# A change to a kernel

A Trainium2 kernel in raw Bass. Each change is traced through the code before it is run; then its result is given, and at the end why.

## The inputs

From the reference program:

~~~python
kernel_name = 'mk_adj_resnorm_d4_adj_r2_2a14a9'
~~~

The reference program's inputs, by name, type and shape:

~~~text
x: float32 [16, 512, 64]
adj: float32 [16, 512, 512]
nodemask: bool [16, 512]
L0_gnn_W1: float32 [64, 128]
L0_gnn_b1: float32 [128]
L0_gnn_W2: float32 [128, 64]
L0_gnn_b2: float32 [64]
L1_gnn_kernel: float32 [64, 64]
L2_gnn_gamma: float32 [64]
L2_gnn_beta: float32 [64]
L2_gnn_W: float32 [64, 64]
L2_gnn_b: float32 [64]
L3_gnn_W1: float32 [64, 64]
L3_gnn_b1: float32 [64]
L3_gnn_W2: float32 [64, 64]
L3_gnn_b2: float32 [64]
L3_gnn_W_ih: float32 [192, 64]
L3_gnn_b_ih: float32 [192]
L3_gnn_W_hh: float32 [192, 64]
L3_gnn_b_hh: float32 [192]
~~~

## The kernel

This version passes the check below. Parts that the changes do not touch are left out, as marked.

~~~python
from contextlib import ExitStack
import concourse.bass as bass
from concourse import mybir
ALU = mybir.AluOpType
ACT = mybir.ActivationFunctionType
DT = mybir.dt
F32, F16, BF16, U16, I16, I32, U8 = DT.float32, DT.float16, DT.bfloat16, DT.uint16, DT.int16, DT.int32, DT.uint8
B, N, C, H = 16, 512, 64, 128
P = 128
NT = N // P
PAIRS = B // 2
G = 16
SPAN = N // G
WORD = 16
NH = N // WORD
K = 6
TRIM, KEEP = 10, 2
QW = (0.25, 0.5, 0.25)
EPS = 1e-5
SLOTS = 4
CW = 8
GROUPS = C // 8
STEEP = 64.0
TAUS = 3
MASKS = NT - 1
FIRST, TAG = 0x7F80, 0x7C
DEEP = 4
HOT = 3
BEFORE, PER_STEP = 10, 7
UNITS = K * GROUPS
TURNS = K + K // 2
def comparators(n):
    p = n // 2
    while p:
        q, r, d = n // 2, 0, p
        while True:
            yield p, r, d
            if q == p:
                break
            d, q, r = q - p, q // 2, p
        p //= 2
def sides(t, p, r, d):
    m = sum(1 for i in range(r, N, 2 * p) if i + p + d <= N)
    low = t[:, :, 0:2 * p * m].rearrange("q a (m t w) -> q a m t w", t=2, w=p)[:, :, :, r // p, :]
    if r:
        high = t[:, :, r + d:r + d + 2 * p * m].rearrange("q a (m t w) -> q a m t w", t=2, w=p)[:, :, :, 0, :]
    else:
        high = t[:, :, 0:2 * p * m].rearrange("q a (m t w) -> q a m t w", t=2, w=p)[:, :, :, 1, :]
    return low, high, m
def staying(t, p, d):
    m = (d + p) // (2 * p)
    blocks = t.rearrange("q a (m t w) -> q a m t w", t=2, w=p)
    return blocks[:, :, 0:m, 0, :], blocks[:, :, N // (2 * p) - m:, 1, :]
def wait(eng, sem, value):
    if not isinstance(value, int) or value > 0:
        eng.wait_ge(sem, value)
def hold(eng, sem, value, passed):
    eng.wait_ge(sem, value)
    eng.sem_inc(passed, 1)
def half(g, h):
    return [(q, g * SLOTS + q, g) for q in range(h * SLOTS // 2, (h + 1) * SLOTS // 2)]
def build(nc, x_in, adj_in, mask_in, w0a, b0a, w0b, b0b, k1, gamma, beta, w2, b2,
          w3a, b3a, w3b, b3b, w_ih, b_ih, w_hh, b_hh, out):
    ctx = ExitStack()
    with ctx:
        def sb(name, shape, dt):
            return ctx.enter_context(nc.sbuf_tensor(name, shape, dt))
        def sem(name):
            return ctx.enter_context(nc.semaphore(name))
        parts_d = nc.dram_tensor("parts_d", [3, B, C, N], BF16, kind="Internal").ap()
        adjt_d = nc.dram_tensor("adjt_d", [B, P, NT, N], BF16, kind="Internal").ap()
# ... lines 72 to 94 left out
        with ExitStack() as bank_ctx:
            ring = [bank_ctx.enter_context(nc.psum_tensor(f"ring{i}", [P, 512], F32)) for i in range(2)]
            bcast = bank_ctx.enter_context(nc.psum_tensor("bcast", [P, 3, 512], F32))
            rows = [bank_ctx.enter_context(nc.psum_tensor(f"rows{i}", [P, 512], F32)) for i in range(2)]
            found_bank = bank_ctx.enter_context(nc.psum_tensor("found_bank", [P, 512], F32))
        nb_sum = nv_sum = ring[1][:, 0:NT]
        bank = [ctx.enter_context(nc.psum_tensor(f"bank{i}", [P, 2, 512], F32)) for i in range(SLOTS)]
        sort_ctx = ExitStack()
        with sort_ctx:
            def ss(name, shape, dt):
                return sort_ctx.enter_context(nc.sbuf_tensor(name, shape, dt))
# ... lines 106 to 123 left out
        def sb(name, shape, dt):
            return first_ctx.enter_context(nc.sbuf_tensor(name, shape, dt))
        upper = sb("upper", [P, N], BF16)
        group_id = sb("group_id", [P, G, C], F16)
        first_tag = sb("first_tag", [P, G, C], BF16)
        group_tag = sb("group_tag", [P, G, C], U16)
        one_u = sb("one_u", [P, C], U16)
        sel_a = sb("sel_a", [P, C * 32], F16)
        eq_bias = sb("eq_bias", [P, 1], F32)
        sel_b = sb("sel_b", [P, P * 16], BF16)
        iota_p = sb("iota_p", [P, 1], I32)
        iota_m = sb("iota_m", [P, 2], I32)
        iota_a = sb("iota_a", [P, 1], F32)
        iota_b = sb("iota_b", [P, 1], F32)
        sum16 = sb("sum16", [P, 8], F32)
        sum_to = sb("sum_to", [P, GROUPS, C], F32)
        ones_b = sb("ones_b", [P, 1], BF16)
        below = sb("below", [P, 2, TAUS, G * C], BF16)
        table = sb("table", [P, 3, 2 * GROUPS, C], BF16)
# ... lines 143 to 167 left out
        own = words[:, 0, :].bitcast(BF16).rearrange("p (g c) -> p g c", g=G)
        picked = sb("picked", [P, 4, TAUS, G * C], U16)
        result = sb("result", [P, 4, NT, TAUS, C], U16)
        pool12 = picked[:, :, :, :].rearrange("p w k n -> p (w k n)")
        idx_at = 9 * NT * TAUS * C
        idx = pool12[:, idx_at:idx_at + 2 * NT * K * C].bitcast(F16).rearrange("p (t k d c) -> p t k d c", t=NT, k=K, d=2)
        idx_b = pool12[:, idx_at + 2 * NT * K * C:idx_at + 3 * NT * K * C].bitcast(BF16).rearrange("p (t n) -> p t n", t=NT)
        idx_t = sb("idx_t", [P, K, N], F16)
        idx_bt = sb("idx_bt", [P, 3, N], BF16)
        near = sb("near", [P, DEEP, N], BF16)
        hot = sb("hot", [P, HOT, 2, N], BF16)
        prod = sb("prod", [P, DEEP, N], F32)
        x_now = sb("x_now", [P, NT, C], F32)
        agg = sb("agg", [P, NT, C], F32)
        hid_t = sb("hid_t", [P, N], F32)
        sum_t = sb("sum_t", [P, N], F32)
        feat_t = sum_t[0:C, :]
        pre = sb("pre", [P, NT, C], F32)
        scaled = sb("scaled", [P, NT, C], F32)
# ... lines 187 to 191 left out
        sb = outer
        def slots(name, shape, dt):
            return [sb(f"{name}{i}", shape, dt) for i in range(SLOTS)]
# ... lines 195 to 209 left out
        bn_mom = sb("bn_mom", [C, 2], F32)
        bn_s = sb("bn_s", [C, 4], F32)
        w2f_s = sb("w2f_s", [C + 1, C], F32)
        root = sb("root", [P, B, NT], F32)
        inv_root = sb("inv_root", [P, B, NT], F32)
        last_mom = sb("last_mom", [P, 2, B, NT], F32)
        last_dev = sb("last_dev", [P, B, NT], F32)
        names = """x_loaded w_loaded const cdone xT_ps xT_ev step_done stay_done swap_ready swap_used parts_ready
            parts_out rank_ready rankT_ps rankT_ev mask_ready mT_ps adj_loaded adjb_ready adjT_ps adjT_ev adj_out
            neighT_ready nb_ps middle_ready apart_ready cnt_ps drop_ready rs_ps kept_ready nv_ps nv_read member_ready cw_ps cw_ev
            tile_read limit_ready mask_made mask_used idx_ready idxT_ps idxT_ev table_in adjl_in bc_ps place_ps
            near_ready hot_ready row_ps prod_ready found_ps x_copied nb_read sum_ps sum_ev x1T_ps x1T_ev h_ps h_ev y_ps z_ready
            sd_ready x1_ready tr_ps split_ready g_ps dve_chain out_done sp_passed pe_passed w23_ready wT_ps
            l1_done bT_ps bn_read bn_var bn_dev bn_shift b2f_ps w2f_ready roots2 cur_ready xt_ps xt_ev lin_ps
            cut_ready agg_ps var_ready dev_ready x3_ready ht_ps ht_ev m1_ps m1_ev m2_ps cut2_ready msg_ps msg_ev
            gate_ps rz_ready cand_ready new_ready graph_done last_var last_dev_ready tile_done""".split()
        S = {n: sem(n) for n in names}
        adjs_in = [sem(f"adjs_in{q}") for q in range(SLOTS)]
        block = ctx.enter_context(nc.Block())
        flat = "p a b -> p (a b)"
        nb, en, f1, f2, s1, s2 = (small[:, n, :] for n in range(6))
        def xb(b):
            return x_all[:, :, b, :]
        @block.sync
        def _(sp):
            for t in range(0, NT, 2):
                sp.dma_start(x_all[:, t], x_in.rearrange("b (t p) c -> t p b c", p=P)[t]).then_inc(S["x_loaded"], 16)
            for dst, src in ((w0a_s[0:C, :], w0a), (w0a_s[C:2 * C, :], w0a), (b0a_s[:, :], b0a.rearrange("(h o) -> h o", o=1)), (w0b_s[:, :], w0b),
                             (b0b_s[:, :], b0b.rearrange("(o c) -> o c", o=1)), (k1_s[:, :], k1), (mask_u[:, :], mask_in),
# ... lines 239 to 245 left out
                             (whh_s[C:C + 1, :], b_hh.rearrange("(o c) -> o c", o=1))):
                sp.dma_start(dst, src).then_inc(S["w_loaded"], 16)
            for s in range(3):
                sp.wait_ge(S["parts_ready"], s + 1)
                for h in range(2):
                    sp.dma_start(parts_d[s].rearrange("(a h) c n -> h c a n", h=2)[h], parts[C * h:C * h + C, s]).then_inc(S["parts_out"], 16)
            def load_adj(b):
                sp.dma_start(adj_f[:, :, :], adj_in[b].rearrange("(t p) n -> p t n", p=P)).then_inc(S["adj_loaded"], 16)
            sp.wait_ge(S["parts_out"], 96)
            load_adj(0)
            def body(b, look, d):
                if look is not None:
                    if not (isinstance(look, int) and look == 0):
                        hold(sp, S["row_ps"], look * UNITS, S["sp_passed"])
                    for q in range(4):
                        for s in range(3):
                            sp.dma_start(table[32 * q:32 * q + 32, s, :, 16 * q:16 * q + 16],
                                         parts_d[s, look].rearrange("(g q) (a e) -> q a g e", q=4, e=16)[q]).then_inc(S["table_in"], 16)
                if b is not None:
                    hold(sp, S["adjT_ev"], NT * b + NT, S["sp_passed"])
                    sp.dma_start(adjt_d[b], adj_t[:, :, :]).then_inc(S["adj_out"], 16)
                if d is not None:
                    if not (isinstance(d, int) and d == 0):
                        hold(sp, S["g_ps"], d * NT, S["sp_passed"])
                    hold(sp, S["adj_out"], 16 * d + 16, S["sp_passed"])
                    sp.dma_start(adj_l[:, :, :], adjt_d[d]).then_inc(S["adjl_in"], 16)
                if b is not None and not (isinstance(b, int) and b == B - 1):
                    hold(sp, S["mask_used"], NT * b + NT, S["sp_passed"])
                    load_adj(b + 1)
            body(0, None, None)
            sp.wait_ge(S["cdone"], 2)
            body(1, 0, None)
            with sp.Fori(2, B - 1) as b:
                body(b, b - 1, b - 2)
            body(B - 1, B - 2, B - 3)
            body(None, B - 1, B - 2)
            body(None, None, B - 1)
            sp.wait_ge(S["l1_done"], 1)
            with sp.Fori(0, B // SLOTS) as g0:
                b0 = g0 * SLOTS
                for q in range(SLOTS):
                    b = b0 + q
                    hold(sp, S["graph_done"], b + 1, S["sp_passed"])
                    sp.dma_start(adj_s[q][:, :, :], adjt_d[b]).then_inc(adjs_in[q], 16)
            for t in range(NT):
                sp.wait_ge(S["tile_done"], t + 1)
                sp.dma_start(out.rearrange("b (t p) c -> t p b c", p=P)[t], x_all[:, t]).then_inc(S["out_done"], 16)
            sp.wait_ge(S["out_done"], 64)
        @block.gpsimd
        def _(g):
            n = [0]
            def made(ins):
                ins.then_inc(S["const"], 1)
                n[0] += 1
            def here():
                g.wait_ge(S["const"], n[0])
# ... lines 302 to 312 left out
            here()
            g.drain().then_inc(S["cdone"], 1)
            g.wait_ge(S["parts_out"], 96)
            made(g.iota(iota_p[:, :], [[1, 1]], base=0, channel_multiplier=1))
            made(g.memset(upper[:, :], 1.0))
            sel_a2 = table[:, 0:2, :, :].bitcast(F16).rearrange("p s g c -> p (s g c)")
            made(g.iota(sel_a2, [[0, C], [1, 32]], base=-16, channel_multiplier=0, allow_small_or_imprecise_dtypes=True))
            made(g.memset(sel_a[:, :], 1.0))
            made(g.memset(sum_to[:, :, :], 0.0))
            made(g.memset(sel_b[:, :], 1.0))
            made(g.memset(sum16[:, :], 1.0))
            made(g.memset(ones_b[:, :], 1.0))
            made(g.memset(below[:, :, :, (G - 1) * C:], 1.0))
            made(g.memset(one_u[:, :], 1.0))
            made(g.memset(first_at[:, (G - 1) * C:], 0.0))
            made(g.iota(group_id[:, :, :], [[1, G], [0, C]], base=0, channel_multiplier=0, allow_small_or_imprecise_dtypes=True))
            made(g.iota(group_tag[:, :, :], [[1024, G], [0, C]], base=0, channel_multiplier=0, allow_small_or_imprecise_dtypes=True))
            here()
            made(g.affine_select(out=upper[:, :], in_=upper[:, :], compare_op=ALU.is_ge, fill=0.0, base=0,
                                 pattern=[[1, N]], channel_multiplier=-1))
            made(g.affine_select(out=sel_a2, in_=sel_a2, compare_op=ALU.is_ge, fill=0.0, base=0,
                                 pattern=[[1, C * 32]], channel_multiplier=-32))
            made(g.affine_select(out=sel_a[:, :], in_=sel_a[:, :], compare_op=ALU.is_ge, fill=0.0, base=C * 32,
                                 pattern=[[1, C * 32]], channel_multiplier=-32))
            made(g.affine_select(out=sel_b[:, :], in_=sel_b[:, :], compare_op=ALU.is_ge, fill=0.0, base=0,
                                 pattern=[[1, P * 16]], channel_multiplier=-16))
            made(g.affine_select(out=sum16[:, :], in_=sum16[:, :], compare_op=ALU.is_ge, fill=0.0, base=0,
                                 pattern=[[-16, 8]], channel_multiplier=1))
            here()
            made(g.affine_select(out=sel_a2, in_=sel_a2, compare_op=ALU.is_ge, fill=0.0, base=31,
                                 pattern=[[-1, C * 32]], channel_multiplier=32))
            made(g.affine_select(out=sel_a[:, :], in_=sel_a[:, :], compare_op=ALU.is_ge, fill=0.0, base=31 - C * 32,
                                 pattern=[[-1, C * 32]], channel_multiplier=32))
            made(g.affine_select(out=sel_b[:, :], in_=sel_b[:, :], compare_op=ALU.is_ge, fill=0.0, base=15,
                                 pattern=[[-1, P * 16]], channel_multiplier=16))
            made(g.affine_select(out=sum16[:, :], in_=sum16[:, :], compare_op=ALU.is_ge, fill=0.0, base=15,
                                 pattern=[[16, 8]], channel_multiplier=-1))
            here()
            made(g.tensor_tensor(sel_a[:, :], sel_a[:, :], sel_a2, ALU.add))
            for g8 in range(GROUPS):
                made(g.tensor_copy(sum_to[:, g8, 8 * g8:8 * g8 + 8], sum16[:, :]))
            here()
            made(g.memset(table[:, :, :, :], 0.0))
            here()
            g.drain().then_inc(S["cdone"], 1)
        @block.tensor
        def _(pe):
# ... lines 360 to 379 left out
            def turn_adj(b):
                for j in range(NT):
                    for i in range(NT):
                        if j == 0:
                            pe.wait_ge(S["adjb_ready"], NT * b + i + 1)
                        if i == 0 and j >= 2:
                            pe.wait_ge(S["adjT_ev"], NT * b + j - 1)
                        ins = tp(bcast[:, j % 2, :].bitcast(BF16)[:, P * i:P * i + P], adj_b[:, i, P * j:P * j + P], identb[:, :])
                    ins.then_inc(S["adjT_ps"], 1)
            issued = [0]
            def units(l, n):
                while l is not None and issued[0] < n:
                    u = issued[0]
                    if u + 2 < UNITS:
                        spread(l, u + 2)
                    lookup(l, u)
                    if u % 2 and u >= 3:
                        total(l, u - 3)
                        total(l, u - 2)
                    issued[0] += 1
            def graph(b, l):
                pe.wait_ge(S["neighT_ready"], b + 1)
                for i in range(NT):
                    for j in range(NT):
                        ins = mm(nb_sum[:, i:i + 1], neigh_t[:, j, P * i:P * i + P], ones_b[:, :], start=(j == 0), stop=(j == NT - 1))
                ins.then_inc(S["nb_ps"], 1)
                for i in range(NT):
                    pe.wait_ge(S["adjT_ev"], NT * b + NT)
                    if i == 1:
                        pe.wait_ge(S["nb_read"], b + 1)
                    if i >= 2:
                        pe.wait_ge(S["apart_ready"], NT * b + i - 1)
                    for j in range(NT):
                        ins = mm(ring[i % 2][:, P * j:N], neigh_t[:, j, P * i:P * i + P], upper[:, 0:N - P * j], start=(j == 0), stop=(j == NT - 1))
                    ins.then_inc(S["cnt_ps"], 1)
                    units(l, i + 1)
                units(l, NT + 1)
                for j in range(NT):
                    pe.wait_ge(S["apart_ready"], NT * b + NT)
                    pe.wait_ge(S["drop_ready"], NT * b + NT)
                    if j >= 2:
                        pe.wait_ge(S["kept_ready"], NT * b + j - 1)
                    mm(ring[j % 2][:, :], identb[:, :], drop1[:, j, :], start=True, stop=False)
                    for i in range(NT):
                        ins = mm(ring[j % 2][:, P * i:P * i + P], drop1[:, i, P * j:P * j + P], identb[:, :], start=False, stop=(i == NT - 1))
                    ins.then_inc(S["rs_ps"], 1)
                    units(l, NT + 2 + j)
                pe.wait_ge(S["kept_ready"], NT * b + NT)
                for i in range(NT):
                    for j in range(NT):
                        ins = mm(nv_sum[:, i:i + 1], kept_t[:, j, P * i:P * i + P], ones_b[:, :], start=(j == 0), stop=(j == NT - 1))
                ins.then_inc(S["nv_ps"], 1)
                units(l, BEFORE)
                pe.wait_ge(S["member_ready"], NT * b + NT)
            def chunk(b, i, n):
                u = CW * i + n
                if u >= 2:
                    pe.wait_ge(S["cw_ev"], NT * CW * b + u - 1)
                for j in range(NT):
                    ins = mm(ring[u % 2][:, :], kept_t[:, j, P * i:P * i + P], member[:, j, n // 2, 512 * (n % 2):512 * (n % 2) + 512],
                             start=(j == 0), stop=(j == NT - 1))
                ins.then_inc(S["cw_ps"], 1)
            def spread(l, u):
                k, g8 = divmod(u, GROUPS)
                at, row = 32 * 8 * g8, (k % 2) * C + 8 * g8
                if u:
                    pe.wait_ge(S["near_ready"], UNITS * l + u)
                elif not (isinstance(l, int) and l == 0):
                    pe.wait_ge(S["near_ready"], UNITS * l)
                mm(bcast[:, 2, :], sel_b[:, 16 * row:16 * row + P], idx_bt[:, k // 2, :], start=True, stop=True).then_inc(S["place_ps"], 1)
                if u:
                    pe.wait_ge(S["hot_ready"], UNITS * l + u)
                mm(bcast[:, 0, :], sel_a[:, at:at + P], idx_t[:, k, :], start=True, stop=True)
                mm(bcast[:, 1, :], sel_a[:, at + P:at + 2 * P], idx_t[:, k, :], start=True, stop=True).then_inc(S["bc_ps"], 1)
            def lookup(l, u):
                k, g8 = divmod(u, GROUPS)
                if u == 0:
                    pe.wait_ge(S["table_in"], 192 * l + 192)
                pe.wait_ge(S["hot_ready"], UNITS * l + u + 1)
                if u >= 2:
                    pe.wait_ge(S["prod_ready"], UNITS * l + u - 1)
                for h in range(2):
                    for s in range(3):
                        ins = mm(rows[u % 2][C * h:C * h + C, :], table[:, s, 2 * g8 + h, :], hot[:, u % HOT, h, :], start=(s == 0), stop=(s == 2))
                ins.then_inc(S["row_ps"], 1)
            def total(l, u):
                g8, h = u % GROUPS, u % 2
                if u == 0 and not (isinstance(l, int) and l == 0):
                    pe.wait_ge(S["sum_ev"], l)
                pe.wait_ge(S["prod_ready"], UNITS * l + u + 1)
                mm(found_bank[C * h:C * h + C, :], sum_to[:, g8, :], prod[:, u % DEEP, :], start=(u < 2), stop=(u == UNITS - 1),
                   skip_group_check=True).then_inc(S["found_ps"], 1)
            def gather(l):
                hold(pe, S["x_copied"], l + 1, S["pe_passed"])
                for i in range(NT):
                    ins = mm(found_bank[0:C, P * i:P * i + P], x_now[:, i, :], ident[:, :], start=False, stop=(i == NT - 1), skip_group_check=True)
                ins.then_inc(S["sum_ps"], 1)
            def dense_first(d):
                pe.wait_ge(S["sum_ev"], d + 1)
                mm(ring[1][:, :], w0a_s[:, :], sum_t[:, :], start=True, stop=True).then_inc(S["h_ps"], 1)
            def dense_second(d):
                pe.wait_ge(S["h_ev"], d + 1)
                for i in range(NT):
                    mm(ring[0][:, C * i:C * i + C], hid_t[:, P * i:P * i + P], w0b_s[:, :], start=True, stop=False)
                    ins = mm(ring[0][:, C * i:C * i + C], ones_row[:, :], b0b_s[:, :], start=False, stop=True)
                ins.then_inc(S["y_ps"], 1)
            def dense_turn(d):
                hold(pe, S["x1_ready"], d + 1, S["pe_passed"])
                for i in range(NT):
                    ins = tp(ring[1][0:C, P * i:P * i + P], pre[:, i, :], ident[:, :])
                ins.then_inc(S["x1T_ps"], 1)
            def dense_third(d):
                pe.wait_ge(S["x1T_ev"], d + 1)
                for i in range(NT):
                    ins = mm(ring[0][:, C * i:C * i + C], feat_t[:, P * i:P * i + P], k1_s[:, :], start=True, stop=True)
                ins.then_inc(S["tr_ps"], 1)
            def dense_last(d):
                pe.wait_ge(S["split_ready"], d + 1)
                pe.wait_ge(S["adjl_in"], 16 * d + 16)
                for i in range(NT):
                    for j in range(NT):
                        for s in range(3):
                            ins = mm(ring[1][:, C * i:C * i + C], adj_l[:, j, P * i:P * i + P], split3[:, s, j, :],
                                     start=(j == 0 and s == 0), stop=(j == NT - 1 and s == 2))
                    ins.then_inc(S["g_ps"], 1)
            def turn_idx(b):
                pe.wait_ge(S["idx_ready"], b + 1)
                for u in range(TURNS):
                    if u >= 2:
                        pe.wait_ge(S["idxT_ev"], TURNS * b + u - 1)
                    for i in range(NT):
                        if u < K:
                            ins = tp(bcast[:, u % 2, :].bitcast(F16)[:, P * i:P * i + P], idx[:, i, u, :, :].rearrange(flat), identh[:, :])
                        else:
                            ins = tp(bcast[:, u % 2, :].bitcast(BF16)[:, P * i:P * i + P], idx_b[:, i, P * (u - K):P * (u - K) + P], identb[:, :])
                    ins.then_inc(S["idxT_ps"], 1)
                pe.wait_ge(S["idxT_ev"], TURNS * b + TURNS)
            def body(b, l, d, more=True):
                issued[0] = 0
                if l is not None:
                    spread(l, 0)
                    spread(l, 1)
                if b is not None:
                    graph(b, l)
                    for n in range(CW):
                        if n == 1:
                            pe.wait_ge(S["nv_read"], b + 1)
                        chunk(b, 0, n)
                        if n in (1, 3, 5):
                            units(l, BEFORE + (n + 1) // 2)
                    for i in range(NT):
                        for s in range(PER_STEP):
                            if i + 1 < NT:
                                chunk(b, i + 1, s)
                            units(l, BEFORE + PER_STEP * i + s + 1)
                        if i + 1 < NT:
                            chunk(b, i + 1, CW - 1)
                    pe.wait_ge(S["cw_ev"], NT * CW * b + NT * CW)
                at = BEFORE + PER_STEP * NT
                units(l, at)
                if d is not None:
                    dense_first(d)
                units(l, at + 2)
                if d is not None:
                    dense_second(d)
                units(l, at + 4)
                if d is not None:
                    dense_turn(d)
                units(l, at + 5)
                if d is not None:
                    dense_third(d)
                units(l, at + 7)
                if d is not None:
                    dense_last(d)
                units(l, UNITS)
                if l is not None:
                    total(l, UNITS - 2)
                    total(l, UNITS - 1)
                    gather(l)
                if b is not None:
                    if more:
                        turn_adj(b + 1)
                        pe.wait_ge(S["adjT_ev"], NT * b + 2 * NT)
                    turn_idx(b)
# ... lines 564 to 585 left out
            def turn(q, k, src):
                for i in range(NT):
                    ins = tp(bank[q][0:C, k, P * i:P * i + P], src[:, i, :], ident[:, :])
                return ins
# ... lines 590 to 639 left out
        def _(act):
# ... lines 641 to 668 left out
            def convert(b):
                act.wait_ge(S["adj_loaded"], 16 * b + 16)
                if not (isinstance(b, int) and b == 0):
                    act.wait_ge(S["rs_ps"], NT * b)
                else:
                    act.wait_ge(S["parts_out"], 96)
                for i in range(NT):
                    run(adj_b[:, i, :], adj_f[:, i, :], ACT.Copy, accum_out=rowsum[:, b, i:i + 1]).then_inc(S["adjb_ready"], 1)
            def keep_turned(b):
                if not (isinstance(b, int) and b == 0):
                    act.wait_ge(S["cw_ps"], NT * CW * b)
                for j in range(NT):
                    act.wait_ge(S["adjT_ps"], NT * b + j + 1)
                    run(neigh_t[:, j, :], bcast[:, j % 2, :].bitcast(BF16)[:, 0:N], ACT.Copy)
                    run(adj_t[:, j, :], bcast[:, j % 2, :].bitcast(BF16)[:, 0:N], ACT.Copy).then_inc(S["adjT_ev"], 1)
            def apart_from(b, i):
                if i == 0:
                    act.wait_ge(S["middle_ready"], b + 1)
                act.wait_ge(S["cnt_ps"], NT * b + i + 1)
                wait(act, S["drop_ready"], NT * b + i - 1)
                run(apart_of[:, i % 2, :], ring[i % 2][:, :], ACT.Abs, bias=s1[:, i:i + 1]).then_inc(S["apart_ready"], 1)
            def chunk(b, i, n):
                u = CW * i + n
                if n == 0:
                    wait(act, S["tile_read"], NT * b + i - 1)
                    wait(act, S["mask_made"], MASKS * b + (i - 1 if i < 2 else i - 2))
                if n == 2:
                    wait(act, S["tile_read"], NT * b + i)
                act.wait_ge(S["cw_ps"], NT * CW * b + u + 1)
                at = slice(512 * (n % 2), 512 * (n % 2) + 512)
                dst = cnt2[:, i % 2, at] if n < 2 else words[:, n // 2, at] if n < 6 else first[:, at]
                run(dst, ring[u % 2][:, :], ACT.Copy).then_inc(S["cw_ev"], 1)
            def mask(b, i, k):
                if k == 0:
                    act.wait_ge(S["limit_ready"], b + 1)
                    act.wait_ge(S["cw_ev"], NT * CW * b + CW * i + 2)
                    wait(act, S["mask_used"], NT * b + i - 1)
                ins = run(below[:, i % 2, k, 0:(G - 1) * C], cnt2[:, i % 2, 0:(G - 1) * C], ACT.Sigmoid,
                          bias=edge[:, i, k:k + 1], scale=-STEEP)
                if k == 2:
                    ins.then_inc(S["mask_made"], 1)
            spread_to = [0]
            def units(l, n):
                while l is not None and spread_to[0] < min(n, UNITS):
                    spread(l, spread_to[0])
                    spread_to[0] += 1
            def spread(l, u):
                act.wait_ge(S["place_ps"], UNITS * l + u + 1)
                if u >= DEEP:
                    act.wait_ge(S["prod_ready"], UNITS * l + u - DEEP + 1)
                run(near[:, u % DEEP], bcast[:, 2, :], ACT.Copy).then_inc(S["near_ready"], 1)
                act.wait_ge(S["bc_ps"], UNITS * l + u + 1)
                if u >= HOT:
                    act.wait_ge(S["row_ps"], UNITS * l + u - HOT + 1)
                run(hot[:, u % HOT].rearrange(flat), bcast[:, 0:2, :].rearrange(flat), ACT.Relu, bias=eq_bias[:, :]).then_inc(S["hot_ready"], 1)
            def hidden(d):
                act.wait_ge(S["h_ps"], d + 1)
                run(hid_t[:, :], ring[1][:, :], ACT.Relu, bias=b0a_s[:, :]).then_inc(S["h_ev"], 1)
            def root_of(d, n):
                act.wait_ge(S["z_ready"], 3 * d + n + 1)
                run(inv[:, n % 2, :], small[:, 13 if n == 1 else 14, :], ACT.Sqrt).then_inc(S["sd_ready"], 1)
            def feature(d):
                act.wait_ge(S["x1T_ps"], d + 1)
                run(feat_t[:, :], ring[1][0:C, :], ACT.Copy).then_inc(S["x1T_ev"], 1)
            def keep_sum(l, d):
                act.wait_ge(S["sum_ps"], l + 1)
                if d is not None:
                    act.wait_ge(S["tr_ps"], d + 1)
                run(sum_t[:, :], found_bank[:, :], ACT.Copy).then_inc(S["sum_ev"], 1)
            def body(b, l, d, more=True):
                spread_to[0] = 0
                if l is not None:
                    run(x_now[:, :, :], xb(l), ACT.Copy).then_inc(S["x_copied"], 1)
                units(l, 2)
                if b is not None:
                    for i in range(NT):
                        apart_from(b, i)
                        units(l, i + 3)
                    units(l, BEFORE + 2)
                    for n in range(CW):
                        chunk(b, 0, n)
                        if n in (1, 3, 5):
                            units(l, BEFORE + 2 + (n + 1) // 2)
                    for i in range(NT):
                        for s in range(PER_STEP):
                            if i + 1 < NT:
                                chunk(b, i + 1, s)
                                if s in (3, 4, 5):
                                    mask(b, i + 1, s - 3)
                            units(l, BEFORE + 2 + PER_STEP * i + s + 1)
                        if i + 1 < NT:
                            chunk(b, i + 1, CW - 1)
                at = BEFORE + PER_STEP * NT + 2
                units(l, at)
                if d is not None:
                    hidden(d)
                units(l, at + 2)
                if d is not None:
                    root_of(d, 0)
                units(l, at + 4)
                if d is not None:
                    root_of(d, 1)
                    feature(d)
                units(l, at + 6)
                if b is not None and more:
                    convert(b + 1)
                units(l, UNITS)
                if d is not None:
                    root_of(d, 2)
                if l is not None:
                    keep_sum(l, d)
                if b is not None:
                    if more:
                        keep_turned(b + 1)
                    for u in range(TURNS):
                        act.wait_ge(S["idxT_ps"], TURNS * b + u + 1)
                        run(idx_t[:, u, :] if u < K else idx_bt[:, u - K, :], bcast[:, u % 2, :].bitcast(F16 if u < K else BF16)[:, 0:N], ACT.Copy).then_inc(S["idxT_ev"], 1)
# ... lines 786 to 831 left out
        def _(dve):
# ... lines 833 to 835 left out
            def did(ins):
                ins.then_inc(S["dve_chain"], 1)
                count[0] += 1
                return count[0]
            def need(n):
                if n > 0:
                    dve.wait_ge(S["dve_chain"], n)
            def then(ins):
                need(did(ins))
            def restart():
                need(count[0])
                dve.sem_clear(S["dve_chain"])
                count[0] = 0
            def tell(name):
                need(count[0])
                v.engine_nop().then_inc(S[name], 1)
            dve.wait_ge(S["cdone"], 1)
            dve.wait_ge(S["xT_ev"], PAIRS)
            def apart(t, m, p):
                return t.rearrange("q (a m w) -> q a m w", a=PAIRS, w=p)
# ... lines 856 to 901 left out
            def rank_bits(b):
                then(v.tensor_copy(rank_u[:, 0], rank_t[:, :, b, :]))
                did(ts(rank_u[:, 1], rank_u[:, 0], SPAN - 1, None, ALU.bitwise_and))
                then(ts(rank_u[:, 2], rank_u[:, 0], 5, None, ALU.logical_shift_right))
                did(v.tensor_copy(group_of[:, :, :], rank_u[:, 2]))
                did(ts(shares[:, 2].bitcast(U16), rank_u[:, 1], -256.0, 16384.0, ALU.mult, ALU.add))
                did(ts(rank_u[:, 0], rank_u[:, 0], WORD - 1, None, ALU.bitwise_and))
                then(ts(rank_u[:, 1], rank_u[:, 1], 4, None, ALU.logical_shift_right))
                then(tt(rank_u[:, 2], one_u[:, :].unsqueeze(1).to_broadcast([P, NT, C]), rank_u[:, 0], ALU.logical_shift_left))
                then(tt(shares[:, 1], rank_u[:, 2], rank_u[:, 1], ALU.mult))
                then(tt(shares[:, 0], rank_u[:, 2], shares[:, 1], ALU.subtract))
# ... lines 913 to 925 left out
            def graph(b, l):
# ... lines 927 to 933 left out
                members(b, 2)
                dve.wait_ge(S["nb_ps"], b + 1)
                did(ts(en, nb_sum, float(TRIM), None, ALU.is_gt))
                then(ts(small_u[:, 0, :], nb_sum, 1.0, None, ALU.add))
# ... lines 938 to 946 left out
                for i in range(NT):
                    dve.wait_ge(S["apart_ready"], NT * b + i + 1)
                    stt(out=drop1[:, i, :], in0=apart_of[:, i % 2, :], scalar=s2[:, i:i + 1], in1=adj_b[:, i, :], op0=ALU.is_equal, op1=ALU.mult).then_inc(S["drop_ready"], 1)
                    units(l, i + 1)
                members(b, 3)
                units(l, NT + 1)
                for j in range(NT):
                    dve.wait_ge(S["rs_ps"], NT * b + j + 1)
                    then(stt(out=kept_t[:, j, :], in0=ring[j % 2][:, :], scalar=0.0, in1=neigh_t[:, j, :], op0=ALU.is_equal, op1=ALU.mult))
                    tt(kept_t[:, j, P * j:P * j + P], kept_t[:, j, P * j:P * j + P], identb[:, :], ALU.add).then_inc(S["kept_ready"], 1)
                    units(l, NT + 2 + j)
                dve.wait_ge(S["nv_ps"], b + 1)
                for t in range(3):
                    did(ts(mult3[:, :, t], nv_sum, float(t + 1), -float(t + 1), ALU.mult, ALU.add))
# ... lines 961 to 965 left out
                ts(edge[:, :, :], limit[:, :, :], 0.5, STEEP, ALU.add, ALU.mult).then_inc(S["limit_ready"], 1)
                for t in range(3):
                    did(ts(weight[:, :, t, 1], frac3[:, :, t], QW[t] / 4, None, ALU.mult))
                units(l, BEFORE)
                need(count[0])
                for t in range(3):
                    did(ts(weight[:, :, t, 0], weight[:, :, t, 1], -1.0, QW[t], ALU.mult, ALU.add))
                need(count[0])
            def value(l, u):
                dve.wait_ge(S["row_ps"], UNITS * l + u + 1)
                if u >= DEEP:
                    dve.wait_ge(S["found_ps"], UNITS * l + u - DEEP + 1)
                stt(out=prod[:, u % DEEP, :], in0=near[:, u % DEEP, :], scalar=iota_b[:, :], in1=rows[u % 2][:, :], op0=ALU.is_equal, op1=ALU.mult).then_inc(S["prod_ready"], 1)
            valued = [0]
            def units(l, n):
                while l is not None and valued[0] < n:
                    value(l, valued[0])
                    valued[0] += 1
            def select(b, i, l):
                at, cnt = BEFORE + PER_STEP * i, cnt2[:, i % 2]
                dve.wait_ge(S["cw_ev"], NT * CW * b + CW * i + 2)
                last, starts = (G - 1) * C, picked[:, 3].bitcast(BF16)
                need(count[0])
# ... lines 989 to 995 left out
                units(l, at + 1)
                dve.wait_ge(S["cw_ev"], NT * CW * b + CW * i + 6)
                need(count[0])
                if i == 0:
# ... lines 1000 to 1002 left out
                units(l, at + 2)
                dve.wait_ge(S["cw_ev"], NT * CW * b + CW * i + CW)
                ts(first[:, :].bitcast(U16), first[:, :].bitcast(U16), FIRST, None, ALU.bitwise_and).then_inc(S["dve_chain"], 1)
                count[0] += 1
# ... lines 1007 to 1015 left out
                dve.wait_ge(S["tile_read"], NT * b + i + 1)
                tt(starts, starts, first_at[:, :].unsqueeze(1).to_broadcast([P, TAUS, G * C]), ALU.mult).then_inc(S["mask_used"], 1)
                units(l, at + 5)
                need(count[0])
# ... lines 1020 to 1028 left out
            def r3(n):
                return result[:, n].rearrange("p t k c -> p (t k c)")
            tmp = [pool12[:, big * n:big * n + big] for n in range(9)]
            q3 = "p (q c) -> p q c"
            def rows_of(t):
                return t.rearrange(q3, c=C)
            def coarse(s):
                return idx[:, :, :, 0, :].rearrange("p t (q s) c -> p t q s c", s=2)[:, :, :, s, :].rearrange("p t q c -> p (t q) c")
            def fine(s):
                return idx_b[:, :, :].rearrange("p t (q s c) -> p t q s c", s=2, c=C)[:, :, :, s, :].rearrange("p t q c -> p (t q) c")
            def pop(word, x2, x4, x8, t):
                then(ts(t, word, 1, 0x5555, ALU.logical_shift_right, ALU.bitwise_and))
                then(tt(x2, word, t, ALU.subtract))
                did(ts(t, x2, 2, 0x3333, ALU.logical_shift_right, ALU.bitwise_and))
                then(ts(x4, x2, 0x3333, None, ALU.bitwise_and))
                then(tt(x4, x4, t, ALU.add))
                then(ts(t, x4, 4, None, ALU.logical_shift_right))
                then(tt(t, t, x4, ALU.add))
                then(ts(x8, t, 0x0F0F, None, ALU.bitwise_and))
# ... lines 1048 to 1051 left out
            def bits_start():
                then(ts(t, cx, 1023, None, ALU.bitwise_and))
                lim = limit[:, :, :].rearrange("p i t -> p (i t)").unsqueeze(2).to_broadcast([P, NT * TAUS, C])
                then(tt(rows_of(r), lim, rows_of(t), ALU.subtract))
# ... lines 1056 to 1074 left out
            def bits_second():
                then(ts(t, x8, 255, None, ALU.bitwise_and))
                then(tt(bit, r, t, ALU.is_ge))
                did(tt(t, t, bit, ALU.mult))
                then(ts(sh, bit, 3, None, ALU.logical_shift_left))
                then(tt(r, r, t, ALU.subtract))
# ... lines 1081 to 1125 left out
            def norm_a():
                for i in range(NT):
                    did(v.bn_stats(stats[:, i, :], pre[:, i, :]))
                need(count[0])
                for i in range(NT):
                    did(v.bn_aggr(moments[:, i, :], stats[:, i, :]))
                need(count[0])
                then(ts(small[:, 14, :], moments[:, :, 1], EPS, None, ALU.add))
                tell("z_ready")
            def norm_b():
                then(v.reciprocal(inv[:, 0, :], inv[:, 0, :]))
                for i in range(NT):
                    did(ts(pre[:, i, :], pre[:, i, :], moments[:, i, 0:1], inv[:, 0, i:i + 1], ALU.subtract, ALU.mult))
                need(count[0])
            def ffn_end(l):
                dve.wait_ge(S["y_ps"], l + 1)
                for i in range(NT):
                    did(stt(out=pre[:, i, :], in0=ring[0][:, C * i:C * i + C], scalar=mask_t[:, i, bass.ds(l, 1)], in1=x_all[:, i, l, :], op0=ALU.mult, op1=ALU.add))
                need(count[0])
                norm_a()
            def gcn_start(l):
                dve.wait_ge(S["sd_ready"], 3 * l + 1)
                norm_b()
                tell("x1_ready")
                then(ts(small[:, 12, :], rowsum[:, l, :], 1.0, None, ALU.add))
                did(ts(small[:, 11, :], small[:, 12, :], 0.0, None, ALU.is_gt))
                then(ts(small[:, 13, :], small[:, 12, :], 1e-30, None, ALU.max))
                tell("z_ready")
                dve.wait_ge(S["sd_ready"], 3 * l + 2)
                then(v.reciprocal(inv[:, 1, :], inv[:, 1, :]))
                then(tt(inv[:, 1, :], inv[:, 1, :], small[:, 11, :], ALU.mult))
            def gcn_middle(l):
                dve.wait_ge(S["tr_ps"], l + 1)
                product = ring[0][:, 0:NT * C].rearrange("p (t c) -> p t c", t=NT)
                then(tt(scaled[:, :, :], product, inv[:, 1, :].unsqueeze(2).to_broadcast([P, NT, C]), ALU.mult))
                split()
                tell("split_ready")
            def split():
                then(v.tensor_copy(split3[:, 0], scaled[:, :, :]))
                then(tt(agg[:, :, :], scaled[:, :, :], split3[:, 0], ALU.subtract))
                then(v.tensor_copy(split3[:, 1], agg[:, :, :]))
                then(tt(split3[:, 2], agg[:, :, :], split3[:, 1], ALU.subtract))
            def gcn_end(l):
                dve.wait_ge(S["g_ps"], NT * l + NT)
                then(tt(scaled[:, :, :].rearrange(flat), ring[1][:, 0:NT * C], scaled[:, :, :].rearrange(flat), ALU.add))
                for i in range(NT):
                    did(ts(scaled[:, i, :], scaled[:, i, :], inv[:, 1, i:i + 1], 0.0, ALU.mult, ALU.max))
                need(count[0])
                then(tt(pre[:, :, :], pre[:, :, :], scaled[:, :, :], ALU.add))
                norm_a()
            def gcn_done(l):
                dve.wait_ge(S["sd_ready"], 3 * l + 3)
                norm_b()
                then(v.tensor_copy(xb(l), pre[:, :, :]))
            def body(b, l, d):
                valued[0] = 0
                if b is not None:
                    graph(b, l)
                    for i in range(NT):
                        select(b, i, l)
                at = BEFORE + PER_STEP * NT
                units(l, at)
                need(count[0]) if count[0] else None
                if b is not None:
                    bits_start()
                units(l, at + 1)
                if b is not None:
                    bits_first(l, at)
                units(l, at + 2)
                if d is not None:
                    ffn_end(d)
                units(l, at + 3)
                if b is not None:
                    pop(wl, x2, x4, x8, t)
                units(l, at + 4)
                if d is not None:
                    gcn_start(d)
                units(l, at + 5)
                if b is not None:
                    bits_second()
                units(l, at + 6)
                if d is not None:
                    gcn_middle(d)
                if b is not None:
                    bits_third(l, at)
                units(l, at + 8)
                if d is not None:
                    gcn_end(d)
                if b is not None:
                    bits_next(l, at)
                    tell("idx_ready")
                units(l, UNITS)
                if d is not None:
                    gcn_done(d)
                restart()
# ... lines 1221 to 1252 left out
            def cut3(q, name):
                then(v.tensor_copy(cut[q][:, 0], scl[q][:, :, :]))
                then(tt(rest[q][:, :, :], scl[q][:, :, :], cut[q][:, 0], ALU.subtract))
                then(v.tensor_copy(cut[q][:, 1], rest[q][:, :, :]))
                tt(cut[q][:, 2], rest[q][:, :, :], cut[q][:, 1], ALU.subtract).then_inc(S[name], 1)
            def moments_of(q, src):
                for i in range(NT):
                    did(v.bn_stats(stat[q][:, i, :], src[:, i, :]))
                need(count[0])
                for i in range(NT):
                    did(v.bn_aggr(mom[q][:, i, :], stat[q][:, i, :]))
                need(count[0])
            def spread_of(t):
                return t.unsqueeze(2).to_broadcast([P, NT, C])
            def per_tile(bank_half):
                return bank_half[:, 0:NT * C].rearrange("p (t c) -> p t c", t=NT)
# ... lines 1269 to 1329 left out
_INS = ['x', 'adj', 'nodemask', 'L0_gnn_W1', 'L0_gnn_b1', 'L0_gnn_W2', 'L0_gnn_b2', 'L1_gnn_kernel', 'L2_gnn_gamma',
        'L2_gnn_beta', 'L2_gnn_W', 'L2_gnn_b', 'L3_gnn_W1', 'L3_gnn_b1', 'L3_gnn_W2', 'L3_gnn_b2', 'L3_gnn_W_ih',
        'L3_gnn_b_ih', 'L3_gnn_W_hh', 'L3_gnn_b_hh']
_OUTS = [((B, N, C), 'float32')]
def kernel(**inputs):
# ... lines 1335 to 1340 left out
    for name in _INS:
# ... lines 1342 to 1345 left out
        args.append(nc.dram_tensor(f"in_{name}_dram", a.shape, _mybir.dt.from_np(a.dtype), kind="ExternalInput").ap())
    for i, (shape, dtype) in enumerate(_OUTS):
        dt = _mybir.dt.from_np(_np.dtype(dtype))
        args.append(nc.dram_tensor(f"out_{i}_dram", shape, dt, kind="ExternalOutput").ap())
# ... lines 1350 to 1353 left out
~~~

## The check

Each version is built for the chip and then run in the instruction-level simulator with its race detector on. The run must end, and the outputs must be finite and agree with the reference within bounds. A version can fail by a data race, a semaphore race, a deadlock, NaN or inf, wrong values, a read of memory that it has not written, or a refusal by the build. The simulator fills memory that was never written with NaN and refuses most reads of bytes that still belong to an earlier tile. The race detector takes semaphore waits and drains, with what follows from them, as order. Queue order serves between TensorE's matmuls and transposes, except in the row-tile case below; on another engine it does not order a compute instruction's write after an earlier compute instruction's read, whatever the distance. It also counts as data races, when nothing orders them, two engines on one PSUM bank and 32-partition quadrant, reads included; two matmuls from different row tiles of one tiling mode into one bank and quadrant; and two Pool instructions in which different Q7 cores both read or both write the same 16 partitions, the cores being counted from each operand's start partition. A wait on an engine's compute instruction covers its earlier compute instructions. Most reads of SBUF or PSUM bytes last written under another tensor's name are refused, padding included.

## Change 1, to the kernel above

~~~diff
--- before.py
+++ after.py
@@ -26,6 +26,7 @@
 FIRST, TAG = 0x7F80, 0x7C
 DEEP = 4
 HOT = 3
+NEAR = 6
 BEFORE, PER_STEP = 10, 7
 UNITS = K * GROUPS
 TURNS = K + K // 2
@@ -130,7 +131,6 @@
         one_u = sb("one_u", [P, C], U16)
         sel_a = sb("sel_a", [P, C * 32], F16)
         eq_bias = sb("eq_bias", [P, 1], F32)
-        sel_b = sb("sel_b", [P, P * 16], BF16)
         iota_p = sb("iota_p", [P, 1], I32)
         iota_m = sb("iota_m", [P, 2], I32)
         iota_a = sb("iota_a", [P, 1], F32)
@@ -174,7 +174,7 @@
         idx_b = pool12[:, idx_at + 2 * NT * K * C:idx_at + 3 * NT * K * C].bitcast(BF16).rearrange("p (t n) -> p t n", t=NT)
         idx_t = sb("idx_t", [P, K, N], F16)
         idx_bt = sb("idx_bt", [P, 3, N], BF16)
-        near = sb("near", [P, DEEP, N], BF16)
+        near = sb("near", [P, NEAR, N], BF16)
         hot = sb("hot", [P, HOT, 2, N], BF16)
         prod = sb("prod", [P, DEEP, N], F32)
         x_now = sb("x_now", [P, NT, C], F32)
@@ -216,7 +216,7 @@
         last_dev = sb("last_dev", [P, B, NT], F32)
         names = """x_loaded w_loaded const cdone xT_ps xT_ev step_done stay_done swap_ready swap_used parts_ready
             parts_out rank_ready rankT_ps rankT_ev mask_ready mT_ps adj_loaded adjb_ready adjT_ps adjT_ev adj_out
-            neighT_ready nb_ps middle_ready apart_ready cnt_ps drop_ready rs_ps kept_ready nv_ps nv_read member_ready cw_ps cw_ev
+            near_in neighT_ready nb_ps middle_ready apart_ready cnt_ps drop_ready rs_ps kept_ready nv_ps nv_read member_ready cw_ps cw_ev
             tile_read limit_ready mask_made mask_used idx_ready idxT_ps idxT_ev table_in adjl_in bc_ps place_ps
             near_ready hot_ready row_ps prod_ready found_ps x_copied nb_read sum_ps sum_ev x1T_ps x1T_ev h_ps h_ev y_ps z_ready
             sd_ready x1_ready tr_ps split_ready g_ps dve_chain out_done sp_passed pe_passed w23_ready wT_ps
@@ -253,6 +253,16 @@
                 sp.dma_start(adj_f[:, :, :], adj_in[b].rearrange("(t p) n -> p t n", p=P)).then_inc(S["adj_loaded"], 16)
             sp.wait_ge(S["parts_out"], 96)
             load_adj(0)
+            def places(l, lo, hi):
+                for u in range(lo, hi):
+                    k, g8 = divmod(u, GROUPS)
+                    row = (k % 2) * C + 8 * g8
+                    if u == 0:
+                        hold(sp, S["idxT_ev"], TURNS * l + TURNS, S["sp_passed"])
+                    if u >= NEAR:
+                        hold(sp, S["prod_ready"], UNITS * l + u - NEAR + 1, S["sp_passed"])
+                    sp.dma_start(near[:, u % NEAR, :].rearrange("(a e) n -> a e n", e=16),
+                                 idx_bt[row:row + 8, k // 2, :].unsqueeze(1).to_broadcast([8, 16, N])).then_inc(S["near_in"], 16)
             def body(b, look, d):
                 if look is not None:
                     if not (isinstance(look, int) and look == 0):
@@ -261,6 +271,7 @@
                         for s in range(3):
                             sp.dma_start(table[32 * q:32 * q + 32, s, :, 16 * q:16 * q + 16],
                                          parts_d[s, look].rearrange("(g q) (a e) -> q a g e", q=4, e=16)[q]).then_inc(S["table_in"], 16)
+                    places(look, 0, NEAR)
                 if b is not None:
                     hold(sp, S["adjT_ev"], NT * b + NT, S["sp_passed"])
                     sp.dma_start(adjt_d[b], adj_t[:, :, :]).then_inc(S["adj_out"], 16)
@@ -269,9 +280,13 @@
                         hold(sp, S["g_ps"], d * NT, S["sp_passed"])
                     hold(sp, S["adj_out"], 16 * d + 16, S["sp_passed"])
                     sp.dma_start(adj_l[:, :, :], adjt_d[d]).then_inc(S["adjl_in"], 16)
+                if look is not None:
+                    places(look, NEAR, BEFORE + PER_STEP * NT)
                 if b is not None and not (isinstance(b, int) and b == B - 1):
                     hold(sp, S["mask_used"], NT * b + NT, S["sp_passed"])
                     load_adj(b + 1)
+                if look is not None:
+                    places(look, BEFORE + PER_STEP * NT, UNITS)
             body(0, None, None)
             sp.wait_ge(S["cdone"], 2)
             body(1, 0, None)
@@ -319,7 +334,6 @@
             made(g.iota(sel_a2, [[0, C], [1, 32]], base=-16, channel_multiplier=0, allow_small_or_imprecise_dtypes=True))
             made(g.memset(sel_a[:, :], 1.0))
             made(g.memset(sum_to[:, :, :], 0.0))
-            made(g.memset(sel_b[:, :], 1.0))
             made(g.memset(sum16[:, :], 1.0))
             made(g.memset(ones_b[:, :], 1.0))
             made(g.memset(below[:, :, :, (G - 1) * C:], 1.0))
@@ -334,8 +348,6 @@
                                  pattern=[[1, C * 32]], channel_multiplier=-32))
             made(g.affine_select(out=sel_a[:, :], in_=sel_a[:, :], compare_op=ALU.is_ge, fill=0.0, base=C * 32,
                                  pattern=[[1, C * 32]], channel_multiplier=-32))
-            made(g.affine_select(out=sel_b[:, :], in_=sel_b[:, :], compare_op=ALU.is_ge, fill=0.0, base=0,
-                                 pattern=[[1, P * 16]], channel_multiplier=-16))
             made(g.affine_select(out=sum16[:, :], in_=sum16[:, :], compare_op=ALU.is_ge, fill=0.0, base=0,
                                  pattern=[[-16, 8]], channel_multiplier=1))
             here()
@@ -343,8 +355,6 @@
                                  pattern=[[-1, C * 32]], channel_multiplier=32))
             made(g.affine_select(out=sel_a[:, :], in_=sel_a[:, :], compare_op=ALU.is_ge, fill=0.0, base=31 - C * 32,
                                  pattern=[[-1, C * 32]], channel_multiplier=32))
-            made(g.affine_select(out=sel_b[:, :], in_=sel_b[:, :], compare_op=ALU.is_ge, fill=0.0, base=15,
-                                 pattern=[[-1, P * 16]], channel_multiplier=16))
             made(g.affine_select(out=sum16[:, :], in_=sum16[:, :], compare_op=ALU.is_ge, fill=0.0, base=15,
                                  pattern=[[16, 8]], channel_multiplier=-1))
             here()
@@ -441,12 +451,7 @@
                 ins.then_inc(S["cw_ps"], 1)
             def spread(l, u):
                 k, g8 = divmod(u, GROUPS)
-                at, row = 32 * 8 * g8, (k % 2) * C + 8 * g8
-                if u:
-                    pe.wait_ge(S["near_ready"], UNITS * l + u)
-                elif not (isinstance(l, int) and l == 0):
-                    pe.wait_ge(S["near_ready"], UNITS * l)
-                mm(bcast[:, 2, :], sel_b[:, 16 * row:16 * row + P], idx_bt[:, k // 2, :], start=True, stop=True).then_inc(S["place_ps"], 1)
+                at = 32 * 8 * g8
                 if u:
                     pe.wait_ge(S["hot_ready"], UNITS * l + u)
                 mm(bcast[:, 0, :], sel_a[:, at:at + P], idx_t[:, k, :], start=True, stop=True)
@@ -713,10 +718,6 @@
                     spread(l, spread_to[0])
                     spread_to[0] += 1
             def spread(l, u):
-                act.wait_ge(S["place_ps"], UNITS * l + u + 1)
-                if u >= DEEP:
-                    act.wait_ge(S["prod_ready"], UNITS * l + u - DEEP + 1)
-                run(near[:, u % DEEP], bcast[:, 2, :], ACT.Copy).then_inc(S["near_ready"], 1)
                 act.wait_ge(S["bc_ps"], UNITS * l + u + 1)
                 if u >= HOT:
                     act.wait_ge(S["row_ps"], UNITS * l + u - HOT + 1)
@@ -972,10 +973,11 @@
                     did(ts(weight[:, :, t, 0], weight[:, :, t, 1], -1.0, QW[t], ALU.mult, ALU.add))
                 need(count[0])
             def value(l, u):
+                dve.wait_ge(S["near_in"], 16 * (UNITS * l + u + 1))
                 dve.wait_ge(S["row_ps"], UNITS * l + u + 1)
                 if u >= DEEP:
                     dve.wait_ge(S["found_ps"], UNITS * l + u - DEEP + 1)
-                stt(out=prod[:, u % DEEP, :], in0=near[:, u % DEEP, :], scalar=iota_b[:, :], in1=rows[u % 2][:, :], op0=ALU.is_equal, op1=ALU.mult).then_inc(S["prod_ready"], 1)
+                stt(out=prod[:, u % DEEP, :], in0=near[:, u % NEAR, :], scalar=iota_b[:, :], in1=rows[u % 2][:, :], op0=ALU.is_equal, op1=ALU.mult).then_inc(S["prod_ready"], 1)
             valued = [0]
             def units(l, n):
                 while l is not None and valued[0] < n:
~~~

### Trace

1. Hunks in order.
 - `NEAR = 6` added.
 - `sel_b` (4096 B per partition) removed; `near` grows from 4 to 6 rows of 1024 B.
 - Semaphore `near_in` added; `place_ps` and `near_ready` keep their names.
 - SP: new `places(l, lo, hi)`, reads `idx_bt`, writes `near[:, u % 6]`, increments `near_in`; called for units 0..5, 6..37 and 38..47.
 - GpSimd: one memset and two `affine_select` on `sel_b` removed.
 - PE `spread`: waits on `near_ready` and the matmul into `bcast[:, 2]` removed.
 - ACT `spread`: waits on `place_ps` and `prod_ready` and the copy into `near` removed.
 - DVE `value`: waits `near_in`, reads `near[:, u % NEAR]`.

2. Space and constants. `near` grows by 2048 B and `sel_b` gives back 4096 B, so the total falls. `made` counts its own instructions, so three fewer keep `here()` consistent. No printed line still uses `sel_b`.

3. Values. The old matmul took columns `16*row : 16*row+P` of `sel_b`, so output partition m received row `row + m//16` of `idx_bt`. For u=9, k=1 and g8=1 give row 72, source 72..79, chunk 0. For u=47, k=5 and g8=7 give row 120, source 120..127, chunk 2. The intended copy puts source row a on partitions 16a..16a+15, which is the same map, and BF16 goes to BF16 with no cast. The intent is right.

4. Operand form. Does the destination reach those partitions? `near[:, u % NEAR, :].rearrange("(a e) n -> a e n", e=16)` has dim 0 of 8 steps of 16 rows, and dim 1 of 16 steps of one whole row (3072 elements), then N. The Trainium skill, DMA: Bandwidth & Descriptors, says an SBUF-side pattern whose non-leading dim steps partitions builds and runs but mis-addresses, since the partition comes from dim 0 alone. On silicon only partitions 0, 16, ..., 112 would be addressed, the rest landing up to 15 × 6144 B further along the same row. The existing table loads have one partition dim on the SBUF side, so they give no comparison. Whether this simulator walks the pattern flat or as the chip does is not shown. The suspicion stays open as a possible F or G.

5. Source. `idx_bt[row:row+8, k // 2, :].unsqueeze(1).to_broadcast([8, 16, N])` has one partition dim, then step 0 × 16, then N. A source may repeat elements; this side is legal.

6. Are `idx_bt` bytes written before the first read? ACT writes it at turns 6..8 and increments `idxT_ev`; `hold(sp, S["idxT_ev"], TURNS * l + TURNS, ...)` asks 9 for l=0, 18 for l=1, 144 for l=15. That is the complete count for the graph, closing the read after write.

7. Can ACT overwrite `idx_bt` for graph l+1 while DMAs of l still read it? PE calls `turn_idx(l+1)` after `total(l, 47)`, which waits `prod_ready >= 48*l + 48`. DVE produced that after waiting `near_in >= 16*(48*l + 48)`, the exact total of every DMA issued so far, because the next graph's `places` sits behind `idxT_ev`. All are landed, so this closes.

8. Slot reuse in `near`. u=6 waits `prod_ready >= 48*l + 1`, the read of u=0; u=20 waits 15, the read of u=14; u=47 waits 42, the read of u=41. Each is the previous reader of the slot. Units 0..5 of graph l have no such hold, but `idxT_ev >= 9*l + 9` follows PE's wait on all products of l-1, through `idxT_ps`. Writes after reads are ordered.

9. Deadlock on SP? In `body(1, 0, None)`, `places(0, 0, 6)` needs 9 turns, done at the end of the engines' body(0). `adjT_ev` for b comes from the body before. Units 6..37 need products up to the 32nd. `load_adj(b+1)` follows, behind `mask_used >= 4*b + 4`; DVE reaches the i=3 increment before `units(l, at + 5)` with at=31, thus after at most 35 values, all below the 38 supplied. ACT reaches `convert(b+1)` after 46 spreads, and by then SP has issued `load_adj` and the later units, whose only need is `prod_ready`. `adj_l` is issued before unit 6, while `dense_last` comes at unit 47. No cycle appears.

10. Removed waits on PE and ACT. Bank 2 of `bcast` has no writer or reader left. For banks 0 and 1, PE still waits `hot_ready >= 48*l + u` for u>0, and u=0 follows `turn_idx`'s final `idxT_ev` wait. `hot` still waits `row_ps` three units back. `prod` still waits `found_ps`. These close.

11. What does DVE's new wait prove? For l=0, u=0 it is `near_in >= 16`. SP issues six DMAs in a row for u=0..5 with no hold between them after the first, all incrementing the one `near_in`, up to 96. The skill's DMA page says each participating engine posts its own +1, and on HWDGE the sequencer posts the remaining 16 - k at once. The outer dims here are 8 and 8, so k would be at most 8 by that rule: each DMA could post 8 immediately. Two DMAs issued then give 16 with no data landed. The page warns of exactly this: two DMAs in flight on one semaphore let a wait pass early.

12. Does another wait order the copy for u=0 before `value(0, 0)`? `row_ps >= 1` follows `hot_ready` and `table_in`; neither follows the `near` DMA. The product holds come only at u=6, and themselves depend on the reads. For a middle trip, u=20: the wait is 336, while u=21..25 may be in flight once products 16..20 exist; their increments can stand in for u=20's. At the last, u=47: 768 is the full total for l=0 and is sound, but the earlier waits are not.

13. Comparison of counts elsewhere. `table_in` takes 12 DMAs and waits 192 per graph, a full total; `parts_out` waits 96 of 96; the layer 3 loads use a separate `adjs_in[q]` per slot. None of these printed waits takes an intermediate sum as `near_in` does, so they do not excuse it.

14. Weighing. The intermediate `near_in` waits can be met by increments of later DMAs, on the first six units already and on every schedule SP can follow. The same hole leaves the read of `near` unordered, a data race as its consequence, but the ambiguous wait comes first. The partition step of the destination is a second fault whose effect depends on how the simulator walks the pattern. The forecast is a semaphore race on `near_in`, at DVE's first wait of 16 with six DMAs in flight.

Verdict before the run: it fails with a semaphore race (chance of passing: 7 in 100).

### Result

The version was refused by the build.

~~~text
AssertionError: Cannot rearrange SBTensorHandle or PSumTensorHandle across different partitions
  line 233, in build: @block.sync
  line 292, in _: body(1, 0, None)
  line 274, in body: places(look, 0, NEAR)
  line 264, in places: sp.dma_start(near[:, u % NEAR, :].rearrange("(a e) n -> a e n", e=16),
~~~

## Trying a fix

The message refuses `near[:, u % NEAR, :].rearrange("(a e) n -> a e n", e=16)`, the destination form that step 4 suspected; `places(look, 0, NEAR)` is merely its first caller. Step 11's early-met `near_in` waits are the next fault. Needed: a destination whose partitions form one dim, with the 16-fold repeat made in DRAM, and one semaphore per `near` slot.

~~~diff
--- before.py
+++ after.py
@@ -71,4 +71,5 @@
         parts_d = nc.dram_tensor("parts_d", [3, B, C, N], BF16, kind="Internal").ap()
         adjt_d = nc.dram_tensor("adjt_d", [B, P, NT, N], BF16, kind="Internal").ap()
+        near_d = nc.dram_tensor("near_d", [3, P, 16, N], BF16, kind="Internal").ap()
         x_all = sb("x_all", [P, NT, B, C], F32)
         ident = sb("ident", [P, P], F32)
@@ -217,5 +218,5 @@
         names = """x_loaded w_loaded const cdone xT_ps xT_ev step_done stay_done swap_ready swap_used parts_ready
             parts_out rank_ready rankT_ps rankT_ev mask_ready mT_ps adj_loaded adjb_ready adjT_ps adjT_ev adj_out
-            near_in neighT_ready nb_ps middle_ready apart_ready cnt_ps drop_ready rs_ps kept_ready nv_ps nv_read member_ready cw_ps cw_ev
+            near_out neighT_ready nb_ps middle_ready apart_ready cnt_ps drop_ready rs_ps kept_ready nv_ps nv_read member_ready cw_ps cw_ev
             tile_read limit_ready mask_made mask_used idx_ready idxT_ps idxT_ev table_in adjl_in bc_ps place_ps
             near_ready hot_ready row_ps prod_ready found_ps x_copied nb_read sum_ps sum_ev x1T_ps x1T_ev h_ps h_ev y_ps z_ready
@@ -226,4 +227,5 @@
         S = {n: sem(n) for n in names}
         adjs_in = [sem(f"adjs_in{q}") for q in range(SLOTS)]
+        near_in = [sem(f"near_in{q}") for q in range(NEAR)]
         block = ctx.enter_context(nc.Block())
         flat = "p a b -> p (a b)"
@@ -260,8 +262,11 @@
                     if u == 0:
                         hold(sp, S["idxT_ev"], TURNS * l + TURNS, S["sp_passed"])
+                        for s in range(3):
+                            sp.dma_start(near_d[s], idx_bt[:, s, :].unsqueeze(1).to_broadcast([P, 16, N])).then_inc(S["near_out"], 16)
+                        hold(sp, S["near_out"], 48 * l + 48, S["sp_passed"])
                     if u >= NEAR:
                         hold(sp, S["prod_ready"], UNITS * l + u - NEAR + 1, S["sp_passed"])
-                    sp.dma_start(near[:, u % NEAR, :].rearrange("(a e) n -> a e n", e=16),
-                                 idx_bt[row:row + 8, k // 2, :].unsqueeze(1).to_broadcast([8, 16, N])).then_inc(S["near_in"], 16)
+                    sp.dma_start(near[:, u % NEAR, :],
+                                 near_d[k // 2].rearrange("p e n -> (p e) n")[16 * row:16 * row + P]).then_inc(near_in[u % NEAR], 16)
             def body(b, look, d):
                 if look is not None:
@@ -974,5 +979,5 @@
                 need(count[0])
             def value(l, u):
-                dve.wait_ge(S["near_in"], 16 * (UNITS * l + u + 1))
+                dve.wait_ge(near_in[u % NEAR], 16 * (UNITS // NEAR * l + u // NEAR + 1))
                 dve.wait_ge(S["row_ps"], UNITS * l + u + 1)
                 if u >= DEEP:
~~~

Both sides of a unit's load are now [128, 512], and three stores per graph make the repeated rows, waited at the full 48. Each slot takes 48 / 6 = 8 loads per graph, and its next load follows the product that waited for the previous one. Overwriting `near_d` follows all products of the graph before, through `idxT_ev`. The risks are the step-0 SBUF source of the stores and shifted addresses over left-out sort tensors; a pass is likelier than not. Chance of passing: 74 in 100.

The patched version passed the check.

The pass confirms that the refused form is gone and that the patched order satisfies the check; the patched version was not run on a chip. The patch cures the fault. "Needed" is too strong for the repeat "made in DRAM": the message asks only that partitions not be rearranged. The direct copy is given up for three stores and a wait per graph. The `near_in` hunk was not tested alone; `place_ps` and `near_ready` stay unused.

## Why change 1 failed

The deciding rule comes from the build: an SBUF or PSUM handle may not be rearranged across partitions. The Trainium skill's DMA page says of such a pattern that it "Builds and runs but mis-addresses"; here it is refused at the rearrange, but both call the form wrong. Before the change the `sel_b` matmul spread the rows over the partitions, and ACT copied them into `near` with whole partitions.

On a chip. The build refuses this version, so no program exists and nothing reaches a chip.

The trace in hindsight. Step 4 reached the right line and the right skill rule, then left it as a "possible F or G" that depended on how the simulator walks the pattern. It assumed that the build accepts the call. Every other printed SBUF `rearrange`, such as `"p (g c) -> p g c"`, leaves the partition letter whole; this one alone splits it. A build refusal comes before any semaphore is simulated, so step 14 ranked the faults in the wrong order.

Steps 11 and 12 name a second fault, the intermediate waits on the shared `near_in`. The failing version never ran, so no run shows it, but the skill's warning supports the finding. The patched version does not have it: a slot's semaphore is raised again only by a load ordered after the wait that it could satisfy early.

Step 9 puts `dense_last` at unit 47; `units(l, at + 7)` with at = 38 gives 45, which leaves its conclusion standing. Its claim that SP has issued the later units by ACT's 46 spreads is too strong: in `body(1, 0, None)` those spreads prove 41 products, and unit 47 waits for 42. That wait closes no cycle either.

To carry over. When a change puts an SBUF or PSUM tensor of a raw Bass kernel through `rearrange`, check that the partition dimension is left whole; if it is split, expect a build refusal and rank that above any race. When several DMAs in flight raise one semaphore, check also that no wait takes an intermediate count which a later DMA's increments could meet early; one semaphore per slot is one way, and a wait for the full total is another.
